# A change to a kernel

A Trainium2 kernel in raw Bass. Each change is traced through the code before it is run; then its result is given, and at the end why.

## The inputs

The reference program's inputs, by name, type and shape:

~~~text
x: float32 [1250, 512]
src: int32 [20000]
dst: int32 [20000]
edge_attr_4: float32 [20000, 4]
edge_attr_8: float32 [20000, 8]
L0_gnn_Wq: float32 [512, 512]
L0_gnn_Wk: float32 [512, 512]
L0_gnn_Wv: float32 [512, 512]
L0_gnn_Wo: float32 [512, 512]
L0_gnn_ln1_g: float32 [512]
L0_gnn_ln1_b: float32 [512]
L0_gnn_ln2_g: float32 [512]
L0_gnn_ln2_b: float32 [512]
L0_gnn_W1: float32 [512, 256]
L0_gnn_b1: float32 [256]
L0_gnn_W2: float32 [256, 512]
L0_gnn_b2: float32 [512]
L0_ffn_gate_w: float32 [8, 512]
L0_ffn_gate_b: float32 [8]
L0_ffn_w1: float32 [8, 512, 2048]
L0_ffn_b1: float32 [8, 2048]
L0_ffn_w2: float32 [8, 2048, 512]
L0_ffn_b2: float32 [8, 512]
L1_gnn_W_up0: float32 [128, 128]
L1_gnn_W_up1: float32 [128, 128]
L1_gnn_W_mlp1: float32 [8, 64]
L1_gnn_W_mlp2: float32 [64, 64]
L1_gnn_W_mlp3: float32 [64, 64]
L1_gnn_W_mlp4: float32 [64, 512]
L1_gnn_W_out0: float32 [256, 128]
L1_gnn_W_out1: float32 [256, 128]
L1_ffn_Wr_sp: float32 [512, 8]
L1_ffn_br_sp: float32 [8]
L1_ffn_Wr_fq: float32 [512, 8]
L1_ffn_br_fq: float32 [8]
L1_ffn_Ws1: float32 [512, 256]
L1_ffn_bs1: float32 [256]
L1_ffn_Ws2: float32 [256, 512]
L1_ffn_bs2: float32 [512]
L1_ffn_W1_sp: float32 [8, 512, 256]
L1_ffn_b1_sp: float32 [8, 256]
L1_ffn_W2_sp: float32 [8, 256, 512]
L1_ffn_b2_sp: float32 [8, 512]
L1_ffn_W1_fq: float32 [8, 512, 256]
L1_ffn_b1_fq: float32 [8, 256]
L1_ffn_W2_fq: float32 [8, 256, 512]
L1_ffn_b2_fq: float32 [8, 512]
~~~

## The kernel

This version passes the check below. Parts that the changes do not touch are left out, as marked.

~~~python
import math
from contextlib import ExitStack
import concourse.bass as bass
from concourse import mybir
F32 = mybir.dt.float32
F16 = mybir.dt.float16
F32R = mybir.dt.float32r
I32 = mybir.dt.int32
U32 = mybir.dt.uint32
ALU = mybir.AluOpType
ACT = mybir.ActivationFunctionType
X_AXIS = mybir.AxisListType.X
NODES, DIM, EDGES = 1250, 512, 20000
P = 125
TILES = NODES // P
KC = DIM // 128
HEADS, DK = 8, 64
EARLY = 6
RAW_TILES, RAW_HEADS, RESIDENT = 9, 5, 4
RAWS = RAW_HEADS * (RAW_TILES - 1) + RESIDENT
LANES, EPP = 128, 1
HALFB, BLOCKS, REGIONS, REGION, CRING = 64, 2 * TILES, 4, 1024, 12
EMAIN = EDGES // LANES
ETAIL = EDGES - EMAIN * LANES
ECOLS = EMAIN + 1
FILLS = 4
BATCH = 16
GROUP = LANES * EPP
GROUPS = (EDGES + BLOCKS * GROUP) // GROUP
GROUPS += GROUPS % 2
ETILES = GROUPS * EPP
SLOTS = ETILES * LANES
assert GROUPS % 4 == 0 and CRING % 4 == 0
# ... lines 34 to 39 stand in the diff
CAP0 = int(1.2 * NODES / EXPERTS)
ROWS0 = CAP0 + 1
# ... lines 42 to 60 left out
def gnn_moe_gnn_moe(nc, I, out):
# ... lines 62 to 66 left out
    def tile_in(stack, side="left"):
        return lambda name, shape, dt=F32: stack.enter_context(nc.sbuf_tensor(fresh(name), shape, dt, side=side))
    def bank_in(stack):
        return lambda name, shape, dt=F32: stack.enter_context(nc.psum_tensor(fresh(name), shape, dt))
    finished = []
    def sems_in(stack):
        def allocate(*names):
            handles = [nc.alloc_semaphore(name=fresh(n)) for n in names]
            stack.callback(finished.extend, handles)
            return handles
        return allocate
# ... lines 78 to 85 left out
    rec_dram = dram("rec_dram", (SLOTS, REC))
# ... lines 87 to 95 left out
    with top:
        sb = tile_in(top)
        X = sb("X", [P, TILES, DIM])
        FT = sb("FT", [128, KC, NODES])
        ident = sb("ident", [128, 128])
        ones = sb("ones", [128, 128])
        before = sb("before", [128, 128])
# ... lines 103 to 105 left out
        in_x = [X[:].rearrange("p t d -> p (t d)")[:, SLOT * u:SLOT * u + NODES] for u in range(4)]
        count = sb("count", [128, 128])
# ... lines 108 to 114 stand in the diff
                w_in = sems_in(st)("wq_in", "wk_in", "wv_in")
                consts, blanked, fill_ready, filled = sems_in(st)("consts_ready", "tails_blank", "fill_ready", "rec_filled")
                routed, hots_ready, totals, recs_ready, pos_ready = sems_in(st)(
                    "routed", "one_hots_ready", "totals_ready", "recs_ready", "positions_ready")
                scattered = sems_in(st)("recs_scattered0", "recs_scattered1")
                stats_done, root_done, applied, turned, turned_moved = sems_in(st)(
                    "ln_stats", "ln_root", "ln_applied", "x_turned", "turned_moved")
                done, moved, upper_moved, v_moved = sems_in(st)(
                    "product_done", "product_moved", "upper_moved", "values_moved")
                (v_done,) = sems_in(st)("values_done")
# ... lines 125 to 127 left out
                raw_moved = sems_in(st)("raw_moved_by_act", "raw_moved_by_dve")
# ... lines 129 to 137 left out
                EDGE_PARTS = [(0, 8), (8, 48), (48, ECOLS)]
                base, grp = sb("base", [LANES, BLOCKS]), sb("grp", [LANES, BLOCKS])
# ... lines 140 to 143 left out
                def flat_part(tile, part):
                    c0, c1 = EDGE_PARTS[part]
                    return tile[:, BLOCKS * c0:BLOCKS * c1]
                def part_of(tile, part):
                    c0, c1 = EDGE_PARTS[part]
                    return flat_part(tile, part).rearrange("p (b c) -> p b c", c=c1 - c0)
# ... lines 150 to 152 left out
                fill = sb("fill", [LANES, ETILES // FILLS, REC])
                stats, mv = sb("stats", [P, TILES, 6]), sb("mv", [P, TILES, 2])
                root, rstd = sb("root", [P, TILES]), sb("rstd", [P, TILES])
                HT, QT = FT, sb("QT", [128, 2, NODES])
                with ExitStack() as projecting:
                    W = [tile_in(projecting)(f"Wqkv{i}", [128, KC, DIM]) for i in range(3)]
                QS = [sb(f"QS{u}", [128, 2, RAW_HEADS, P], F32R) for u in range(3)]
                ps = pb("ps", [128, 8, 512])
                TOTALS = (6, 7)
                raw_ps = [ps[:P, 3 * r:3 * r + 3, :].rearrange("p b n -> p (b n)") for r in range(2)]
                QF = [QT[:].rearrange("p j n -> p (j n)")[:, RAW_HEADS * P * u:RAW_HEADS * P * (u + 1)]
                      .rearrange("p (h c) -> p h c", h=RAW_HEADS) for u in range(3)]
                PACED = 2 * BATCH
# ... lines 166 to 169 left out
                def raw_head(m):
                    return ((0, 2, 3, 4, 6) if m < RAWS - RESIDENT else (0, 2, 4, 6))[m % RAW_HEADS]
# ... lines 172 to 178 left out
                with nc.Block() as block:
                    @block.sync
                    def _(sp):
# ... lines 182 to 208 left out
                        def fetch_queries(k):
# ... lines 210 to 212 left out
                            for half in range(2):
                                mine = slice(DK * half, DK * (half + 1))
                                sp.dma_start(QF[k % 3][mine, 0:4], q_dram[:, 0:HEADS:2, P * tile:P * (tile + 1)]).then_inc(q_back[k % 3], 16)
# ... lines 216 to 218 left out
                        for m in range(RAWS - RESIDENT):
                            if m in (7, 12, 17):
                                fetch_queries(6 + (m - 7) // 5)
                            sp.wait_ge(raw_moved[m % 2], m // 2 + 1)
                            for p0, p1 in TILE_PARTS:
                                sp.dma_start(raw_dram[m, p0:p1, :], in_x[m % 4][p0:p1]).then_inc(raw_stored[m % 4], 16)
# ... lines 225 to 230 stand in the diff
                        nc.gpsimd.memset(dstI[:, EMAIN:], -1)
                        nc.gpsimd.memset(a4[:, EMAIN, :], 0.0)
# ... lines 233 to 239 left out
                        nc.gpsimd.iota(numbers[:], pattern=[[1, GROUPS]], base=0, channel_multiplier=0,
                                       allow_small_or_imprecise_dtypes=True)
                        nc.gpsimd.iota(count[:], pattern=[[1, 128]], base=0, channel_multiplier=0,
                                       allow_small_or_imprecise_dtypes=True)
                        nc.gpsimd.memset(zeros[:], 0.0).then_inc(consts, 1)
                        pool.wait_ge(consts, 1)
                        nc.gpsimd.affine_select(out=before[:], in_=before[:], compare_op=ALU.is_ge, fill=1.0,
                                                base=0, pattern=[[-1, 128]], channel_multiplier=1)
                        nc.gpsimd.affine_select(out=ident[:], in_=ident[:], compare_op=ALU.not_equal, fill=1.0,
                                                base=0, pattern=[[-1, 128]], channel_multiplier=1)
                        nc.gpsimd.affine_select(out=earlier[:], in_=earlier[:], compare_op=ALU.is_ge, fill=1.0,
                                                base=0, pattern=[[1, 128]], channel_multiplier=-1).then_inc(consts, 1)
# ... lines 252 to 259 left out
                        for c in range(ECOLS):
                            for part, (c0, c1) in enumerate(EDGE_PARTS):
# ... lines 262 to 264 left out
                            batch = c // BATCH
                            jobs_due = len(jobs) * (c - PACED) // (ECOLS - PACED)
                            if c > PACED and jobs_due > len(jobs) * (c - 1 - PACED) // (ECOLS - PACED):
                                pool.wait_ge(done, jobs_due)
                            if c % BATCH == 0 and batch >= 2:
                                pool.wait_ge(scattered[batch % 2], 16 * BATCH * (batch // 2))
# ... lines 271 to 276 stand in the diff
                    @block.vector
                    def _(dve):
# ... lines 279 to 287 left out
                        for b in range(BLOCKS):
                            last = nc.vector.tensor_scalar(ge[:, b, :], dst16[:], float(P * (b // 2) + HALFB * (b % 2)), None, ALU.is_ge)
# ... lines 290 to 361 left out
                        for m in range(KC * len(CHUNKS)):
# ... lines 363 to 365 left out
                            for half in range(2):
                                mine, others = slice(DK * half, DK * (half + 1)), slice(DK * (1 - half), DK * (2 - half))
                                last = nc.vector.tensor_tensor(KT[others, 2 * j + half, c0:c0 + cn], ps[mine, n % 8, 0:cn],
                                                               KT[mine, 2 * j + half, c0:c0 + cn].bitcast(F32), ALU.subtract)
# ... lines 370 to 377 left out
                        for m in range(1, RAWS, 2):
                            dve.wait_ge(raw_scored, m + 1)
                            if m >= 4:
                                dve.wait_ge(raw_stored[m % 4], 32 * (m // 4))
# ... lines 382 to 387 stand in the diff
                        pe.wait_ge(halves_ready, 1)
                        pe.wait_ge(hots_ready, len(EDGE_PARTS))
                        chunks = [(part, c, min(WIDE, c1 - c0 - c)) for part, (c0, c1) in enumerate(EDGE_PARTS) for c in range(0, c1 - c0, WIDE)]
                        chunks.sort(key=lambda chunk: -chunk[2])
                        for which, sums in enumerate((ones16, before16)):
                            for i, (part, c, cn) in enumerate(chunks):
                                last = nc.tensor.matmul(ps[:, TOTALS[which], 0:BLOCKS * WIDE].rearrange("p (b c) -> p b c", c=WIDE)[:, :, 0:cn],
# ... lines 395 to 415 left out
                        def project_values(t):
# ... lines 417 to 419 left out
                            last.then_inc(v_done, 1)
# ... lines 421 to 425 left out
                        pe.wait_ge(v_moved, AHEAD_V)
                        for m in range(RAWS):
                            k = m // RAW_HEADS
                            pe.wait_ge(q_split, k + 1)
                            if m >= 2:
                                pe.wait_ge(raw_moved[m % 2], m // 2)
# ... lines 432 to 437 left out
                            if m % 4 == 3 and t < TILES:
                                if t >= AHEAD_V + 2:
                                    pe.wait_ge(v_moved, t - 1)
                                project_values(t)
                    @block.scalar
                    def _(act):
# ... lines 444 to 465 left out
                        def move_values(t):
                            act.wait_ge(v_done, t + 1)
                            nc.scalar.activation(V[:, t, :], ps[:P, value_bank(t), :], ACT.Copy).then_inc(v_moved, 1)
# ... lines 469 to 480 left out
                        for m in range(0, RAWS, 2):
# ... lines 482 to 484 left out
                            nc.scalar.activation(in_x[m % 4], raw_ps[0][:, 0:NODES], ACT.Copy).then_inc(raw_moved[0], 1)
# ... lines 486 to 489 left out
        def layer_norm(src, dst, gain=None, shift=None, add_to=None, turned_to=None, chunks=None, pool_work=None):
            with ExitStack() as st:
                sb = tile_in(st)
                stats_done, root_done, steps, params, applied = sems_in(st)(
# ... lines 494 to 542 left out
        def turning(stack, src, dst, chunks, ready=None):
            chunks = chunks or [lambda t, k=k: src[:, t, 128 * k:128 * (k + 1)] for k in range(KC)]
            ps = bank_in(stack)("ps", [128, 4, 512])
# ... lines 546 to 563 left out
        def query_tiles(stack):
# ... lines 565 to 569 left out
            def stage(sp, i):
# ... lines 571 to 575 left out
            def split(pool, i, par):
# ... lines 577 to 587 left out
        def dense_params(stack, space):
            sems = sems_in(stack)("wo_in", "w1_in", "w2_in", "ln1_in", "ln2_in", "b2_in", "small_in")
            wo_in, w1_in, w2_in, ln1_in, ln2_in, b2_in, small_in = sems
            flat = space[:].rearrange("p t n -> p (t n)")
# ... lines 592 to 600 left out
            def load(sp):
# ... lines 602 to 608 left out
                sp.dma_start(b2, row(I["L0_gnn_b2"]).broadcast_to([P, DIM])).then_inc(b2_in, 16)
                sp.dma_start(W2, I["L0_gnn_W2"].rearrange("(k p) n -> p k n", p=128)).then_inc(w2_in, 16)
# ... lines 611 to 637 stand in the diff
                    with engine.Fori(0, SETS // AHEAD) as r:
                        for k in range(AHEAD):
                            body(AHEAD * r + k, k)
                    for g in range(SETS // AHEAD * AHEAD, SETS):
                        body(g, g % AHEAD)
# ... lines 643 to 660 stand in the diff
                            pool.sem_inc(granted, 1)
                        groups(pool, grant)
                        split(pool, 0, 0)
# ... lines 664 to 672 stand in the diff
                            step(nc.vector.tensor_copy(srcI[:, mine], RECS[:, mine, 0]))
                            nc.vector.tensor_scalar(parityI[:, mine], srcI[:, mine], 1, None, ALU.bitwise_and)
                            step(nc.vector.tensor_scalar(srcI[:, mine], srcI[:, mine], 1, None, ALU.arith_shift_right))
                            nc.vector.tensor_copy(RECS[:, mine, 0], srcI[:, mine])
                            step(nc.vector.scalar_tensor_tensor(out=key16[:, groups_of, :].rearrange("p g t -> p (g t)"),
                                                                in0=parityI[:, mine], scalar=float(HALFB), in1=RECS[:, mine, 1],
                                                                op0=ALU.mult, op1=ALU.add))
                        keys(0)
                        dve.wait_ge(numbered, 1)
                        def one_hots(g, k):
# ... lines 683 to 702 stand in the diff
                                spotI[0:1, SET * g:SET * (g + 1)], [mybir.EngineType.PE], min_val=0, max_val=(REGIONS - 1) * REGION,
                                skip_runtime_bounds_check_because="the table holds a block number masked to the regions, times their size")
                            pe.wait_ge(hot, g + 1)
                            for t in range(SET):
                                slot = (SET * g + t) % CRING
                                for c0, cn in PARTS:
                                    last = nc.tensor.matmul(ps[:, bass.ds(spots[t] + c0, cn)], ohD[:, g % AHEAD, :, t],
                                                            ohS[:, slot, c0:c0 + cn], start=False, stop=False, skip_group_check=True)
# ... lines 711 to 717 stand in the diff
                            rows = HALFB if half == 0 else P - HALFB
                            first = REGION * (b % REGIONS)
                            if b < BLOCKS - 1:
                                end = act.value_load(endI[0:1, b:b + 1], min_val=CRING, max_val=ETILES + CRING)
                                act.wait_ge(counted, end)
                            else:
                                act.wait_ge(counted, ETILES + CRING)
                            for odd in range(2):
                                nc.scalar.activation(masks(i)[HALFB * half:HALFB * half + rows, odd:NODES:2],
                                                     ps[HALFB * odd:HALFB * odd + rows, first:first + HALFN], ACT.Ln,
                                                     bias=least[HALFB * odd:HALFB * odd + rows, :], scale=4.0).then_inc(logged, 1)
                            if b + REGIONS < BLOCKS:
                                act.wait_ge(logged, 2 * (b + 1))
                                nc.scalar.activation(ps[:, first:first + HALFN], zeros[:, 0:1].to_broadcast([128, HALFN]),
                                                     ACT.Copy).then_inc(evicted, 1)
        def attend(KT, V, masks, T, QS, tiles_scored, q_split, stage, split, load_params):
            with ExitStack() as st:
                sb, pb = tile_in(st), bank_in(st)
# ... lines 736 to 738 left out
                spread, lifted, deepened = sems_in(st)("inverse_spread", "values_lifted", "mask_deepened")
                zeroed, x_back = sems_in(st)("rows_zeroed", "x_back")
                raw_in = sems_in(st)(*[f"raw_in{u}" for u in range(4)])
                S = sb("S", [P, 2, NODES])
# ... lines 743 to 768 left out
                with nc.Block() as block:
                    @block.sync
                    def _(sp):
# ... lines 772 to 782 left out
                        sp.wait_ge(masked, HEADS * EARLY)
# ... lines 784 to 796 left out
                    def _(pe):
# ... lines 798 to 831 left out
                        def step(r, par, h, earlier, after):
                            i = 2 * r + par
                            n = HEADS * i + h
                            if after >= 2 and n + 2 in scored_at:
                                pe.wait_ge(masked, older[n + 2] + 1)
                                scores(n + 2)
                            if earlier >= 2:
                                if h % 2 == 0:
                                    pe.wait_ge(copied, 2 * n)
                                if h == 2:
                                    pe.wait_ge(normed, i + 1)
                                values(par if h >= 2 else 1 - par, (h // 2 - 1) % PAIRS, h % 2)
                                if h == 1:
                                    spread_inverse(1 - par, i)
                            if after >= 1:
                                pe.wait_ge(copied, 2 * (n + 1))
                                pe.wait_ge(probs_ready, n + 2)
                                turn(n + 1)
# ... lines 850 to 855 left out
                        pe.wait_ge(copied, 2 * HEADS * TILES)
# ... lines 857 to 860 left out
                    def _(dve):
                        def deepen(i):
# ... lines 863 to 870 stand in the diff
                                dve.wait_ge(raw_in[raw_number[n] % 4], 32 * (raw_number[n] // 4))
                            nc.vector.tensor_tensor_reduce(
                                out=place_of[n], in0=score_ps[:P, 0:NODES] if n in scored_at else place_of[n],
                                in1=masks(2 * pairs - 2 + par),
# ... lines 875 to 891 left out
                        def step(r, par, h, earlier, after):
                            i = 2 * r + par
                            n = HEADS * i + h
                            if after >= 2:
                                if second_older.get(n + 2) is not None:
                                    dve.wait_ge(turned, 2 * (second_older[n + 2] + 1))
                                ahead = (HEADS * par + h + 2) // HEADS
                                mask(n + 2, ahead % 2, (h + 2) % HEADS, r + 1 + ahead // 2)
                            if h == 1 and earlier >= 2:
                                normalise(i - 1, 1 - par)
                            if after >= 1:
                                if earlier >= 3:
                                    dve.wait_ge(valued, pairs_before(r, par, h))
                                copy(n + 1, h + 1)
                            if h == 3 and i + 1 < TILES:
                                deepen(i + 1)
                            if h == HEADS - 1:
                                dve.wait_ge(probs_ready, n + 1)
                                nc.vector.reciprocal(rz[:], z[:, par, :]).then_inc(inverse, 1)
                                nc.vector.tensor_scalar(has[:], mx[:, par, h:h + 1], 1e20, None, ALU.is_lt).then_inc(inverse, 1)
# ... lines 912 to 918 stand in the diff
                        for r in range(TILES // 2):
                            two_tiles(r, step, r == 0, r == TILES // 2 - 1)
# ... lines 921 to 937 left out
                        def step(r, par, h, earlier, after):
                            n = 2 * HEADS * r + HEADS * par + h
                            if h == 1 and earlier >= 2:
                                lift(2 * r + par - 1, 1 - par)
                            if after >= 2:
                                ahead = (HEADS * par + h + 2) // HEADS
                                exp(n + 2, ahead % 2, (h + 2) % HEADS)
                            if after >= 1:
                                if earlier >= 3:
                                    act.wait_ge(valued, pairs_before(r, par, h))
                                copy(n + 1, h + 1)
# ... lines 949 to 954 left out
        def dense(N, probs, best, bestI, params, edge_work, sync_work, pool_work):
# ... lines 956 to 958 left out
            with ExitStack() as st:
                sb, pb = tile_in(st), bank_in(st)
# ... lines 961 to 966 left out
                mixed, stats1, root1, steps, normed1 = sems_in(st)("mixed", "stats1", "root1", "steps", "normed1")
# ... lines 968 to 1234 left out
        def edge_inputs(stack):
            sb = tile_in(stack)
            RECS = sb("RECS_mlp", [128, ETILES, REC])
            W1b, W2b, W3b = sb("W1b", [128, 4, 128]), sb("W2b", [128, 128]), sb("W3b", [128, 128])
            blank, loaded = sems_in(stack)("mlp_blank", "mlp_loaded")
# ... lines 1240 to 1247 left out
            def load(sp):
                sp.dma_start(RECS[:], rec_dram.rearrange("(p c) w -> p c w", p=128)).then_inc(loaded, 16)
                sp.wait_ge(blank, 1)
                for tile in range(8):
                    half = tile % 2
                    sp.dma_start(W1b[REC * tile + 8:REC * (tile + 1), tile // 2, EHID * half:EHID * (half + 1)], I["L1_gnn_W_mlp1"]).then_inc(loaded, 16)
                for half in range(2):
                    mine = slice(EHID * half, EHID * (half + 1))
                    sp.dma_start(W2b[mine, mine], I["L1_gnn_W_mlp2"]).then_inc(loaded, 16)
                    sp.dma_start(W3b[mine, mine], I["L1_gnn_W_mlp3"]).then_inc(loaded, 16)
            def turn_first(pe, x, bank):
                pe.wait_ge(loaded, 16 * 13)
# ... lines 1260 to 1274 left out
        def edge_layers(stack, inputs, banks):
            RECS, W, done, out, fT, h1 = inputs
# ... lines 1277 to 1281 left out
            def where(step):
                r, rest = divmod(step, 8)
                stage, x = divmod(rest, 2)
# ... lines 1285 to 1287 left out
            def on_pe(pe, step):
                r, stage, x, batch, cols = where(step)
                if batch >= ECHUNKS:
                    return
                pe.wait_ge(out[x], 4 * r + stage)
# ... lines 1293 to 1305 left out
            def on_act(act, step):
                r, stage, x, batch, cols = where(step)
                if batch >= ECHUNKS:
                    return
                act.wait_ge(done[x], 4 * r + stage + 1)
                if stage == 0:
                    used = REC * cols // 64
                    nc.scalar.activation(fT[0:used, x, :], banks[x][0:used, 0:128], ACT.Copy).then_inc(out[x], 1)
                else:
# ... lines 1315 to 1317 left out
                    nc.scalar.activation(dst, banks[x][:, 0:cols], ACT.Silu, scale=scales[stage - 1]).then_inc(out[x], 1)
# ... lines 1319 to 1326 left out
        def place_choices(N, best, bestI, weight, slot_in, slot_out, sync_work, load_rows, edges):
            with ExitStack() as st:
                sb, pb = tile_in(st), bank_in(st)
                steps, numbered, w8_ready, turned, first_out, second_out, compared, ranked = sems_in(st)(
# ... lines 1331 to 1345 left out
                base, node, nodeF = (sb("base", [P, TILES, 2]), sb("node", [P, TILES, 2], I32),
                                     sb("nodeF", [P, TILES, 2]))
                place, kept = sb("place", [P, TILES, 2]), sb("kept", [P, TILES, 2])
                ps = pb("ps", [128, 2, 2048])
# ... lines 1350 to 1354 left out
                with nc.Block() as block:
# ... lines 1356 to 1364 left out
                    def _(pool):
# ... lines 1366 to 1370 left out
                        nc.gpsimd.iota(node[:], pattern=[[P, TILES], [NODES, 2]], base=EXPERTS * ROWS0,
                                       channel_multiplier=1).then_inc(numbered, 1)
# ... lines 1373 to 1389 left out
                    def _(dve):
# ... lines 1391 to 1408 left out
                        dve.wait_ge(numbered, 1)
# ... lines 1410 to 1535 left out
        def experts0(first, hidden_stored):
            with ExitStack() as st:
                sb, pb = tile_in(st), bank_in(st)
# ... lines 1539 to 1553 left out
                flat = FT[:].rearrange("p k n -> p (k n)")
# ... lines 1555 to 1701 left out
        def send_rows(stack, picks, turn_ps, up_ps):
# ... lines 1703 to 1708 left out
            W = sb("Wup", [128, 2, MUL])
# ... lines 1710 to 1811 left out
        def messages(MSG, picks):
            BATCH = 8
# ... lines 1814 to 1817 left out
            with ExitStack() as st:
                sb, pb = tile_in(st), bank_in(st)
                RECS = sb("RECS", [128, ETILES, REC])
                (recs_loaded,) = sems_in(st)("recs_loaded")
                (listed,) = sems_in(st)("blocks_listed")
                arrived = sems_in(st)(*[f"rows_arrived{t}" for t in range(BATCH)])
# ... lines 1824 to 1851 left out
                with nc.Block() as block:
                    @block.sync
                    def _(sp):
                        load_mix(sp)
                        first_added(sp)
                        sp.dma_start(RECS[:], rec_dram.rearrange("(p c) w -> p c w", p=128)).then_inc(recs_loaded, 16)
                        for half in range(2):
                            sp.dma_start(W4[EHID * half:EHID * (half + 1), :], I["L1_gnn_W_mlp4"]).then_inc(w_loaded, 16)
                        for c in range(ECHUNKS):
                            if c == 2:
                                store_rows(sp)
                            if c >= 2:
                                sp.wait_ge(weighed, BATCH // 2 * (c - 1))
# ... lines 1865 to 1867 left out
                    def _(pool):
                        nc.gpsimd.iota(lane[:], pattern=[[1, HALFB]], base=0, channel_multiplier=0,
                                       allow_small_or_imprecise_dtypes=True).then_inc(numbered, 1)
                        pool.sem_inc(products, BATCH)
# ... lines 1872 to 1874 left out
                        def gather(g, par, tiles):
                            nc.gpsimd.tensor_copy(idx[:, par, 0:tiles], srcI[:, bass.ds(BATCH * g, tiles)]).then_inc(idx_ready, 1)
                            pool.wait_ge(idx_ready, g + 2)
                            pool.sem_inc(tick, 1)
                            for t in range(tiles):
                                pool.wait_ge(products, BATCH * g + t + 1)
# ... lines 1881 to 1887 left out
                    def _(pe):
                        def weigh(g, par, pair):
                            if pair == 0:
                                pe.wait_ge(h3_in[par], 16 * (g // 2 + 1) if isinstance(g, int) else 8 * g + 16 - 8 * par)
                            pe.wait_ge(products, BATCH * g + 2 * pair + BATCH - 2)
# ... lines 1893 to 1917 left out
                        def work(g, par, tiles):
                            for t in range(tiles):
# ... lines 1920 to 1926 left out
                                pe.wait_ge(products, n + 1 + BATCH)
                                pe.wait_ge(weighted, n + 1 + BATCH)
# ... lines 1929 to 1932 left out
                    def _(act):
                        def work(g, par, tiles):
                            act.wait_ge(one_hots, g + 1)
                            act.sem_inc(tick, 1)
                            for t in range(tiles):
                                act.wait_ge(summed, BATCH * g + t + 1 + BATCH - OHY)
# ... lines 1939 to 1944 left out
                        nc.scalar.activation(MSG[:, CLEARED_BY_DVE + 4:, :], zeros[:].unsqueeze(1).to_broadcast(rest), ACT.Copy
                                             ).then_inc(cleared, 1)
                        mix_on_act(act)
                        act.wait_ge(recs_loaded, 16)
                        rounds(act, work)
                    @block.vector
                    def _(dve):
                        def take_sums(g1, bank):
                            block = dve.value_load(blocks_of[0:1, bass.ds(g1, 1)], min_val=0, max_val=BLOCKS - 1)
                            dve.wait_ge(summed, g1 + BATCH - LAG + 1)
# ... lines 1955 to 1966 left out
                        def between(t):
                            if t < 2:
                                first = CLEARED_BY_DVE + 2 * t
                                nc.vector.memset(MSG[:, first:first + 2, :], 0.0).then_inc(cleared, 1)
                            elif t == LATE:
                                dve.wait_ge(recs_loaded, 16)
                                nc.vector.tensor_copy(srcI[:], RECS[:, :, 0]).then_inc(idx_ready, 1)
# ... lines 1974 to 1983 left out
                            elif t == LATE + 2:
                                dve.wait_ge(numbered, 1)
# ... lines 1986 to 1988 left out
                        dve.wait_ge(cleared, 3)
                        dve.wait_ge(listed, 1)
                        dve.sem_inc(summed, BATCH)
                        dve.sem_inc(weighted, BATCH)
                        dve.sem_inc(taken, 1)
                        def work(g, par, tiles):
                            for t in range(tiles):
                                n = BATCH * g + t
                                dve.wait_ge(summed, n + BATCH + 1 - SUMS)
                                dve.wait_ge(weighed, BATCH // 2 * g + t // 2 + 1)
# ... lines 1999 to 2007 left out
                                if t == 0 and next_size(g):
                                    dve.wait_ge(weighted, BATCH * g + BATCH)
# ... lines 2010 to 2014 left out
        def tail(MSG, N, top_of, slots, expertI, load_bank, load_biases):
# ... lines 2016 to 2018 left out
            with ExitStack() as st:
                sb, pb = tile_in(st), bank_in(st)
                wout_in, wg_in, ws1_in, ws2_in, bs2_in = sems_in(st)("wout_in", "wg_in", "ws1_in", "ws2_in", "bs2_in")
                bias_turned, bias_ready = sems_in(st)("bias_turned", "bias_ready")
                turned_m, moved_m, mixed, added, stats_done, root_done, steps, scaled = sems_in(st)(
# ... lines 2024 to 2030 left out
                W = sb("Wout", [128, 4, MUL])
# ... lines 2032 to 2048 left out
                pairs = [(((1, 0), (0, 3)), 0)] + [(((0, i), (1, 1 + i)), 2) for i in range(3)]
                jobs = [(m, c0, cn) for c0, cn in CHUNKS for m in range(2)]
                PLACE = 2
                with nc.Block() as block:
# ... lines 2053 to 2068 left out
                    def _(pool):
# ... lines 2070 to 2074 left out
                        nc.gpsimd.iota(rev[:], pattern=[[-1, EXPERTS]], base=EXPERTS, channel_multiplier=0,
                                       allow_small_or_imprecise_dtypes=True).then_inc(reversed_ready, 1)
# ... lines 2077 to 2087 left out
                    def _(pe):
# ... lines 2089 to 2173 left out
                        flat = oh[:].rearrange("p n e -> p (n e)")
                        nc.tensor.matmul(turn_ps[:P, 0:TOTALS], before[:P, :P], flat, start=True, stop=True)
                        nc.tensor.matmul(gate_ps[:P, 0:TOTALS], ones[:P, :P], flat, start=True, stop=True).then_inc(totals, 1)
# ... lines 2177 to 2306 left out
        def bank_weights(stack, bank, up=None):
# ... lines 2308 to 2310 left out
            (loaded,) = sems_in(stack)("bank_loaded_" + bank)
            def load(sp, experts=(0, EXPERTS)):
                mine = slice(*experts)
                sp.dma_start(up[:, mine], I["L1_ffn_W1_" + bank][mine].rearrange("e (k p) n -> p e k n", p=128)
                             ).then_inc(loaded, 16)
                sp.dma_start(down[:, mine], I["L1_ffn_W2_" + bank][mine].rearrange("e (k p) n -> p e k n", p=128)
                             ).then_inc(loaded, 16)
# ... lines 2318 to 2338 left out
        def experts1(expertI, first, space, N_rows, slots_of_second, biases, picks, result):
# ... lines 2340 to 2343 left out
            with ExitStack() as st:
                sb, pb = tile_in(st), bank_in(st)
# ... lines 2346 to 2360 left out
                flat = FT[:].rearrange("p k n -> p (k n)")
# ... lines 2362 to 2368 left out
                with nc.Block() as block:
# ... lines 2370 to 2429 left out
                    def _(pe):
# ... lines 2431 to 2438 left out
                        def up(n):
                            W, _, loaded = resident[n // TT1]
                            if n % TT1 == 0:
                                pe.wait_ge(loaded, 32 if n == 0 else 32 * EXPERTS)
# ... lines 2443 to 2459 left out
                        def down(n):
                            W = resident[n // TT1][1]
# ... lines 2462 to 2531 left out
        first_params = ExitStack()
        with ExitStack() as attention:
            sb1 = tile_in(attention)
# ... lines 2535 to 2541 stand in the diff
            def masks(i):
# ... lines 2543 to 2549 stand in the diff
            best, bestI = sb1("best", [P, TILES, 8]), sb1("bestI", [P, TILES, 8], U32)
            weight = sb1("weight", [P, TILES, 2])
            slot_in, slot_out = sb1("slot_in", [P, TILES, 2], I32), sb1("slot_out", [128, TILES, 2], I32)
            with ExitStack() as first:
                weights_of_first, load_first_weights, load_first_rows = first_weights(first)
                with ExitStack() as routing:
                    sb2 = tile_in(routing)
# ... lines 2557 to 2559 left out
                    first_params.close()
# ... lines 2561 to 2597 left out
~~~

## The check

Each version is built for the chip and then run in the instruction-level simulator with its race detector on. The run must end, and the outputs must be finite and agree with the reference within bounds. A version can fail by a data race, a semaphore race, a deadlock, NaN or inf, wrong values, a read of memory that it has not written, or a refusal by the build. The simulator fills memory that was never written with NaN and refuses most reads of bytes that still belong to an earlier tile.

## Change 1, to the kernel above

~~~diff
--- before.py
+++ after.py
@@ -34,6 +34,9 @@
 EHID = 64
 ECHUNKS = -(-ETILES // 8)
 REC = 16
+EARLY_SETS = 12
+RECS_PARTS = ((0, 4 * EARLY_SETS), (4 * EARLY_SETS, ETILES))
+SET, WIDEN, KEYS = 4, 626, 2 * HALFB
 EPS = 1e-5
 CHUNKS = [(0, 512), (512, 512), (1024, NODES - 1024)]
 EXPERTS = 8
@@ -108,7 +111,7 @@
         tiny = sb("tiny", [128, 1])
         blockI = sb("blockI", [128, GROUPS + 1], I32)
         low = sb("low", [128, GROUPS])
-        def front(KT, V, turnI, spotI, endI):
+        def front(KT, V, turnI, spotI, endI, records, keys_by_tile, nodes16, loaded, numbered):
             with ExitStack() as st:
                 sb, pb = tile_in(st), bank_in(st)
                 dst_in, src_in, attr_in, x_in = sems_in(st)("dst_in", "src_in", "attr_in", "x_in")
@@ -225,6 +228,12 @@
                         sp.wait_ge(x_stored, 32)
                         for u in range(4):
                             sp.wait_ge(raw_stored[u], 32 * (RAWS // 4 - 1))
+                        sp.wait_ge(v_done, TILES)
+                        for b in range(2):
+                            sp.wait_ge(scattered[b], 16 * sum(1 for c in range(ECOLS) if c // BATCH % 2 == b))
+                        for part, (c0, c1) in enumerate(RECS_PARTS):
+                            sp.dma_start(records[:, c0:c1, :], rec_dram.rearrange("(p c) w -> p c w", p=128)[:, c0:c1, :]
+                                         ).then_inc(loaded[part], 16)
                     @block.gpsimd
                     def _(pool):
                         nc.gpsimd.memset(srcI[:, EMAIN:], 0)
@@ -271,6 +280,11 @@
                             pool.indirect_dma_start(
                                 out=rec_dram, out_offset=bass.IndirectOffsetOnAxis(ap=pos[0:rows_of, c:c + 1], axis=0),
                                 in_=recs[0:rows_of, c, :], in_offset=None).then_inc(scattered[batch % 2], 16)
+                        pool.wait_ge(v_done, TILES)
+                        nc.gpsimd.iota(keys_by_tile, pattern=[[1, KEYS], [0, SET]], base=0, channel_multiplier=0,
+                                       allow_small_or_imprecise_dtypes=True)
+                        nc.gpsimd.iota(nodes16, pattern=[[1, WIDEN]], base=0, channel_multiplier=0,
+                                       allow_small_or_imprecise_dtypes=True).then_inc(numbered, 1)
                         for b in range(2):
                             mine = sum(1 for c in range(ECOLS) if c // BATCH % 2 == b)
                             pool.wait_ge(scattered[b], 16 * mine)
@@ -382,6 +396,9 @@
                             nc.vector.tensor_copy(in_x[m % 4], raw_ps[1][:, 0:NODES]).then_inc(raw_moved[1], 1)
                             if m in (7, 11, 17, 21, 27, 31):
                                 split_lower(m // 5 + 2)
+                        dve.wait_ge(raw_moved[0], RAWS // 2)
+                        dve.wait_ge(v_moved, TILES)
+                        nc.vector.memset(ps[:], 0.0)
                     @block.tensor
                     def _(pe):
                         pe.wait_ge(consts, 2)
@@ -611,27 +628,18 @@
                 sp.dma_start(g2, row(I["L0_gnn_ln2_g"]).broadcast_to([P, DIM])).then_inc(ln2_in, 16)
                 sp.dma_start(s2, row(I["L0_gnn_ln2_b"]).broadcast_to([P, DIM])).then_inc(ln2_in, 16)
             return sems, (Wo, W1, W2, g1, s1, g2, s2, b2, braw, Wraw, biasB), load
-        def count_edges(masks, stage, split, turnI, spotI, endI):
+        def count_edges(masks, stage, split, turnI, spotI, endI, RECS, keys_by_tile, nodes16, loaded, numbered):
             HALFN = NODES // 2
-            WIDEN = 626
             PARTS = [(0, 512), (512, HALFN - 512)]
-            SET = 4
             AHEAD, SETS = CRING // SET, GROUPS // SET
-            EARLY_ROUNDS = 4
             with ExitStack() as st:
                 sb, pb = tile_in(st), bank_in(st)
-                RECS = sb("recs_in", [128, ETILES, REC])
-                PARTS_OF_RECS = ((0, SET * AHEAD * EARLY_ROUNDS), (SET * AHEAD * EARLY_ROUNDS, ETILES))
-                loaded = sems_in(st)("recs_loaded0", "recs_loaded1")
-                numbered, cleared, steps, hot, counted, logged, evicted = sems_in(st)(
-                    "nodes_numbered", "cleared", "steps", "one_hots_ready", "counted", "logged",
-                    "evicted")
+                steps, hot, counted, logged, evicted, least_set = sems_in(st)(
+                    "steps", "one_hots_ready", "counted", "logged", "evicted", "least_set")
                 (granted,) = sems_in(st)("region_granted")
-                nodes16 = sb("nodes16", [128, WIDEN], F16)
                 srcI, parityI = sb("srcI", [128, ETILES], I32), sb("parityI", [128, ETILES], I32)
                 key16 = sb("key16", [128, GROUPS, EPP], F16)
                 ohS, ohD = sb("ohS", [128, CRING, WIDEN], F16), sb("ohD", [128, CRING // SET, 2 * HALFB, SET], F16)
-                keys_by_tile = sb("keys_by_tile", [128, 2 * HALFB, SET], F16)
                 least = sb("least", [128, 1])
                 ps = pb("ps", [128, REGIONS * REGION])
                 def groups(engine, body):
@@ -643,18 +651,11 @@
                 with nc.Block() as block:
                     @block.sync
                     def _(sp):
-                        for part, (c0, c1) in enumerate(PARTS_OF_RECS):
-                            sp.dma_start(RECS[:, c0:c1, :], rec_dram.rearrange("(p c) w -> p c w", p=128)[:, c0:c1, :]
-                                         ).then_inc(loaded[part], 16)
                         sp.wait_ge(loaded[1], 16)
                         stage(sp, 0)
                     @block.gpsimd
                     def _(pool):
-                        nc.gpsimd.memset(least[:], 2.0 ** -60)
-                        nc.gpsimd.iota(keys_by_tile[:], pattern=[[1, 2 * HALFB], [0, SET]], base=0, channel_multiplier=0,
-                                       allow_small_or_imprecise_dtypes=True)
-                        nc.gpsimd.iota(nodes16[:], pattern=[[1, WIDEN]], base=0, channel_multiplier=0,
-                                       allow_small_or_imprecise_dtypes=True).then_inc(numbered, 1)
+                        nc.gpsimd.memset(least[:], 2.0 ** -60).then_inc(least_set, 1)
                         def grant(g, k):
                             turn = pool.value_load(turnI[0:1, bass.ds(SET * g + SET, 1)], min_val=1, max_val=BLOCKS)
                             pool.wait_ge(evicted, turn)
@@ -664,9 +665,8 @@
                     @block.vector
                     def _(dve):
                         step = Chain(dve, steps)
-                        nc.vector.memset(ps[:], 0.0).then_inc(cleared, 1)
                         def keys(part):
-                            c0, c1 = PARTS_OF_RECS[part]
+                            c0, c1 = RECS_PARTS[part]
                             mine, groups_of = slice(c0, c1), slice(c0 // EPP, c1 // EPP)
                             dve.wait_ge(loaded[part], 16)
                             nc.vector.tensor_tensor(RECS[:, mine, 1], RECS[:, mine, 1], low[:, groups_of], ALU.subtract)
@@ -683,20 +683,22 @@
                             n = SET * g
                             dve.wait_ge(granted, g + 1)
                             dve.wait_ge(counted, n + SET)
-                            nc.vector.tensor_tensor(ohD[:, k], keys_by_tile[:],
+                            nc.vector.tensor_tensor(ohD[:, k], keys_by_tile,
                                                     key16[:, n:n + SET, :].rearrange("p a t -> p (a t)")
                                                     .unsqueeze(1).to_broadcast([128, 2 * HALFB, SET]), ALU.is_equal)
                             for t in range(SET):
-                                last = nc.vector.tensor_scalar(ohS[:, SET * k + t, :], nodes16[:], RECS[:, n + t, 0:1],
+                                last = nc.vector.tensor_scalar(ohS[:, SET * k + t, :], nodes16, RECS[:, n + t, 0:1],
                                                                None, ALU.is_equal)
                             last.then_inc(hot, 1)
                         for g in range(SETS):
-                            if g == AHEAD * EARLY_ROUNDS:
+                            if g == EARLY_SETS:
                                 keys(1)
                             one_hots(g, g % AHEAD)
+                        dve.wait_ge(logged, 4)
+                        step(nc.vector.scalar_tensor_tensor(out=masks(0), in0=masks(0), scalar=2.5e28, in1=masks(0),
+                                                            op0=ALU.mult, op1=ALU.min))
                     @block.tensor
                     def _(pe):
-                        pe.wait_ge(cleared, 1)
                         pe.sem_inc(counted, CRING)
                         for g in range(SETS):
                             _, spots = nc.values_load_multi_w_load_instructions(
@@ -711,7 +713,7 @@
                             last.then_inc(counted, SET)
                     @block.scalar
                     def _(act):
-                        act.wait_ge(numbered, 1)
+                        act.wait_ge(least_set, 1)
                         act.sem_inc(evicted, REGIONS)
                         for b in range(BLOCKS):
                             i, half = b // 2, b % 2
@@ -863,8 +865,8 @@
                             nc.vector.scalar_tensor_tensor(out=masks(i), in0=masks(i), scalar=2.5e28, in1=masks(i),
                                                            op0=ALU.mult, op1=ALU.min).then_inc(deepened, 1)
                         def mask(n, par, h, pairs):
-                            if h == 0:
-                                dve.wait_ge(deepened, 2 * pairs - 1 + par)
+                            if h == 0 and n:
+                                dve.wait_ge(deepened, n // HEADS)
                             if n in scored_at:
                                 dve.wait_ge(scored, scored_at[n])
                             elif raw_number[n] >= RESIDENT:
@@ -912,7 +914,6 @@
                                 dve.wait_ge(inverse, 3 * i + 2)
                                 nc.vector.tensor_scalar(rz_wide[:], rz[:].unsqueeze(2).to_broadcast([P, HEADS, DK]),
                                                         has[:], None, ALU.mult).then_inc(inverse, 1)
-                        deepen(0)
                         mask(0, 0, 0, 1)
                         mask(1, 0, 1, 1)
                         copy(0, 0)
@@ -2535,7 +2536,13 @@
             KT, V = sb1("KT", [128, HEADS, NODES], F32R), sb1("V", [P, TILES, DIM])
             turnI, spotI = sb1("turnI", [128, GROUPS + 1], I32), sb1("spotI", [128, GROUPS], I32)
             endI = sb1("endI", [128, BLOCKS], I32)
-            front(KT, V, turnI, spotI, endI)
+            flat = FT[:].rearrange("p k n -> p (k n)")
+            marks_at, nodes_at = ETILES * REC, ETILES * REC + KEYS * SET // 2
+            records = flat[:, 0:ETILES * REC].rearrange("p (t w) -> p t w", w=REC)
+            keys_by_tile = flat[:, marks_at:nodes_at].bitcast(F16).rearrange("p (k t) -> p k t", t=SET)
+            nodes16 = flat[:, nodes_at:nodes_at + WIDEN // 2].bitcast(F16)
+            recs_loaded, (numbered,) = sems_in(attention)("recs_loaded0", "recs_loaded1"), sems_in(attention)("nodes_numbered")
+            front(KT, V, turnI, spotI, endI, records, keys_by_tile, nodes16, recs_loaded, numbered)
             recycle()
             early_masks = tile_in(first_params, side="right")("early_masks", [128, EARLY, NODES])
             late_masks = sb1("late_masks", [P, TILES - EARLY, NODES])
@@ -2543,7 +2550,7 @@
                 return early_masks[:P, i, :] if i < EARLY else late_masks[:, i - EARLY, :]
             *params, load_params = dense_params(first_params, early_masks)
             QS, tiles_scored, q_split, stage, split = query_tiles(attention)
-            count_edges(masks, stage, split, turnI, spotI, endI)
+            count_edges(masks, stage, split, turnI, spotI, endI, records, keys_by_tile, nodes16, recs_loaded, numbered)
             attend(KT, V, masks, FT, QS, tiles_scored, q_split, stage, split, load_params)
         with ExitStack() as moe:
             sb1 = tile_in(moe)
~~~

### Trace

1. Hunks, in order.
- H1: constants `EARLY_SETS = 12`, `RECS_PARTS`, `SET, WIDEN, KEYS = 4, 626, 128`.
- H2: `front` gains `records`, `keys_by_tile`, `nodes16`, `loaded`, `numbered`.
- H3: the sync queue of `front` waits on `v_done` and `scattered`, then loads `rec_dram` into `records` (`loaded[0..1]`).
- H4: GpSimd in `front` waits on `v_done`, runs two iotas, raises `numbered`.
- H5: VectorE in `front` waits on `raw_moved[0]` and `v_moved`, then zeroes all 8 banks of the `ps` of `front`.
- H6: `count_edges` drops its own `RECS`, `nodes16`, `keys_by_tile` and `cleared`, and adds `least_set`.
- H7: the loads and iotas leave `count_edges`; the `least` memset raises `least_set`.
- H8: the memset of the `ps` of `count_edges` goes.
- H9: operands renamed, `keys(1)` at `EARLY_SETS`, `masks(0)` deepened after `logged >= 4`, `pe.wait_ge(cleared, 1)` removed.
- H10: ScalarE waits on `least_set` in place of `numbered`.
- H11, H12: the `deepened` wait in `attend` changes and `deepen(0)` goes.
- H13: the three views are carved out of `FT`; their semaphores live in `attention`.

2. Sizes. `GROUPS = (20000 + 20*128) // 128 = 176`, even, so `ETILES = 176` and `SETS = 44`. The old split was `SET * AHEAD * EARLY_ROUNDS = 4*3*4 = 48`; the new one is `4 * 12 = 48`, and `keys(1)` comes at g = 12 in both. `flat` has 4*1250 = 5000 fp32 columns. `records` takes 0..2816. `keys_by_tile` takes 2816..3072, which is 256 fp32 or 512 fp16 = 128 × 4. `nodes16` takes 3072..3385, which is 313 fp32 or 626 fp16. The ranges are disjoint and end below 5000. SBUF use falls, so no space sum is needed.

3. Overwriting `FT` inside `front`. `HT, QT = FT, ...` makes `FT` the transposed input of the projections. Are all its readers finished before H3 and H4 write? `project_values` ends in `last.then_inc(v_done, 1)`. It is called in the `for m in range(RAWS)` loop, after the Q/K jobs. The Trainium skill, page "TensorE: Matmul & The Clock Gate", states that matmuls start and end in program order. So `v_done >= 10` covers every earlier TensorE read of `FT`. The bodies of the raw-score matmuls are left out; the printed names point to `QS` and `KT`. The DMA writes 0..2816 and the iotas write 2816..3385, so these two never meet.

4. Reading `rec_dram` in H3. `EMAIN = 156`, `ECOLS = 157`, batches 0..9. Even batches hold 5*16 = 80 columns, so the wait is 1280. Odd batches hold 4*16 + 13 = 77 columns, so the wait is 1232. These are the full final counts, the same as the GpSimd waits with `16 * mine`, so no partial sum of increments meets them. The fill DMAs (`filled`) write `rec_dram` too; their waits lie in lines left out. GpSimd waits on `v_done` before its final `scattered` waits. TensorE needs no later GpSimd work in the printed lines, so no cycle shows.

5. The memset in H5. `RAWS = 5*8 + 4 = 44`. ScalarE moves m = 0, 2, …, 42, which is 22 increments of `raw_moved[0]`, and `RAWS // 2 = 22` matches. `v_moved >= 10` covers all `move_values` reads. VectorE itself waited `raw_scored >= 44` at m = 43, which closes the TensorE writes. What remains is its neighbour, the m = 43 `tensor_copy` out of `raw_ps[1]` (banks 3..5), with no wait on `raw_moved[1]`. This is a write after a read on one queue. VectorE's queue is strict FIFO, and the measured same-engine hazard concerns read after write. The risk stays small, though no line closes it.

6. Who writes the bytes that `count_edges` accumulates into? The memset in H5 names the tile from `ps = pb("ps", [128, 8, 512])`, allocated under the `ExitStack` of `front` and released when `front` returns. `count_edges` allocates `ps = pb("ps", [128, REGIONS * REGION])`. `bank_in` passes the name through `fresh(name)`, so this is a different tensor. It is 4096 fp32, 16 KiB per partition, the same physical banks. H8 removed its only opening write, `nc.vector.memset(ps[:], 0.0).then_inc(cleared, 1)`.

7. First accesses of the new `ps`. At g = 0, t = 0 TensorE issues `matmul(ps[:, bass.ds(spots[t] + c0, cn)], ..., start=False, stop=False)`. The Trainium skill, page "PSUM — Partial Sum Buffer", says such a matmul adds to the element where the written-bit is set. It also says VectorE writes leave the bits alone. The matmuls of `front` left bits set on the columns they wrote, unless a later first matmul cleared that bank. For example, `ps[mine, n % 8, 0:cn]` and the value banks span these columns. So the first matmul adds onto 512 columns whose last writer was the tile of `front`. The only other write to the new `ps`, the ScalarE `ACT.Copy` of zeros, comes after block b has been logged. It serves b + 4, so it does not help regions 0..3 on first use. On the chip those bytes hold 0.0 and the sum would be right. The simulator refuses a read of bytes still belonging to an earlier tile, and the accumulation reads exactly such bytes. If the fresh tile counted as NaN-filled instead, the accumulation would read NaN. The bytes were written, only under the earlier tile, so the refusal fits better. This happens on every schedule.

8. Waits lost with the removed blocks. `cleared` goes with the memset. `act.wait_ge(numbered, 1)` formerly covered `least`; `least_set` now covers it directly. `dve.wait_ge(numbered, 1)` and `loaded[part]` remain. They were allocated in `attention`, and `finished` receives them only when that stack closes. What `recycle()` does is left out. `records`, `keys_by_tile` and `nodes16` are views of `FT`, which lives in `top`, so their bytes keep one owner across both functions.

9. Deepening `masks(0)`. Blocks b = 0 and 1 each raise `logged` twice, from one ScalarE queue, so 4 means tile 0 is complete. ScalarE goes on with `masks(1)` and later tiles, which are other bytes. In `attend`, `deepen(i + 1)` at h = 3 now gives counts 1..9 for tiles 1..9. `mask` for n = 8 waits 1, n = 40 waits 5, n = 72 waits 9, all matching. For n = 0 the block boundary and the `step` wait order the write. `attend` reuses `FT` as `T` only in a later block.

10. Weighing. Steps 2 to 4, 8 and 9 close. Step 5 leaves a possible write after read on one queue, earlier in the run but unlikely to be reported. Step 7 is certain: the first non-starting matmul of `count_edges` accumulates onto PSUM bytes last written under the released tile of `front`. The forecast is a refused read of another tile's data, with NaN as the second reading.

Verdict before the run: it reads memory that it has not written, or goes out of bounds (chance of passing: 14 in 100).

### Result

The version failed with a data race.

~~~text
RaceCondition: Single-core race (core 0)
WRITE(ps) without proper synchronization with prior op READ(ps) which is DVE instruction #179, but this WRITE is only synchronized with DVE instructions through #178.
Prior Instruction I-1127 : DVE TensorCopy wait:S[raw_stored3]>=320 out=[dt.float32@X_set+3840:[[5120, 125], [1, 1250]]] in=[dt.float32@ps_set+1536:[[4096, 125], [1, 1250]]]  update:S[raw_moved_by_dve]++1
Current Instruction I-1130 : DVE Memset wait:S[values_moved]>=10 out=[dt.float32@ps_set:[[4096, 128], [1, 4096]]] mode=Const constant=0 
~~~

## Why change 1 failed

Another version passed the same check. Against the failing version (the hunks that bear on the fault; 4 others are left out):

~~~diff
--- before.py
+++ after.py
@@ -396,7 +395,8 @@
                             nc.vector.tensor_copy(in_x[m % 4], raw_ps[1][:, 0:NODES]).then_inc(raw_moved[1], 1)
                             if m in (7, 11, 17, 21, 27, 31):
                                 split_lower(m // 5 + 2)
-                        dve.wait_ge(raw_moved[0], RAWS // 2)
+                        for by in raw_moved:
+                            dve.wait_ge(by, RAWS // 2)
                         dve.wait_ge(v_moved, TILES)
                         nc.vector.memset(ps[:], 0.0)
                     @block.tensor
@@ -641,7 +641,7 @@
                 key16 = sb("key16", [128, GROUPS, EPP], F16)
                 ohS, ohD = sb("ohS", [128, CRING, WIDEN], F16), sb("ohD", [128, CRING // SET, 2 * HALFB, SET], F16)
                 least = sb("least", [128, 1])
-                ps = pb("ps", [128, REGIONS * REGION])
+                ps = banks[:].rearrange("p b n -> p (b n)")
                 def groups(engine, body):
                     with engine.Fori(0, SETS // AHEAD) as r:
                         for k in range(AHEAD):
@@ -2542,7 +2542,9 @@
             keys_by_tile = flat[:, marks_at:nodes_at].bitcast(F16).rearrange("p (k t) -> p k t", t=SET)
             nodes16 = flat[:, nodes_at:nodes_at + WIDEN // 2].bitcast(F16)
             recs_loaded, (numbered,) = sems_in(attention)("recs_loaded0", "recs_loaded1"), sems_in(attention)("nodes_numbered")
-            front(KT, V, turnI, spotI, endI, records, keys_by_tile, nodes16, recs_loaded, numbered)
+            counting = ExitStack()
+            banks = bank_in(counting)("ps", [128, 8, 512])
+            front(KT, V, turnI, spotI, endI, records, keys_by_tile, nodes16, recs_loaded, numbered, banks)
             recycle()
             early_masks = tile_in(first_params, side="right")("early_masks", [128, EARLY, NODES])
             late_masks = sb1("late_masks", [P, TILES - EARLY, NODES])
~~~

The change appends `dve.wait_ge(raw_moved[0], RAWS // 2)`, `dve.wait_ge(v_moved, TILES)` and `nc.vector.memset(ps[:], 0.0)` to VectorE's queue in `front`. In the loop above, m = 43 issues `tensor_copy(in_x[m % 4], raw_ps[1][:, 0:NODES])`, which reads `ps` from column 1536 (bank 3) after `raw_stored[3] >= 32 * 10 = 320`: this is I-1127. The memset I-1130 writes all 4096 columns. Its two waits count ScalarE's copies; neither waits on `raw_moved[1]`, which only the completion of I-1127 brings to 22.

The rule comes from the message: the write is synchronized with DVE instructions through #178 and the read is #179, so a place later in the same queue does not order a write after a read. Before the change the memset opened the next block, `count_edges`, behind the block boundary.

The repair, `for by in raw_moved: dve.wait_ge(by, RAWS // 2)`, waits for all 22 odd-m copies to complete, a true cure.

Harm on a chip is unclear. The Trainium skill, page "VectorE: DVE Perf Modes", measures stale data for same-engine read after write.

The second suspected fault, a fresh `ps` never zeroed under its own name, is absent from the passing version: `count_edges` takes its `ps` from `banks`, and `front` is handed the same `banks`. Its failure alone is not run.

The trace in hindsight. Step 5 found the pair, then set it aside: "The risk stays small, though no line closes it", and step 10 called it "unlikely to be reported". It assumed that a strict FIFO queue orders the completion of a read against the next write, and that an unmeasured hazard is one the detector ignores. To the detector, FIFO alone does not order the completion of a read on VectorE against VectorE's next write. The printed code showed the gap: the copy ends in `.then_inc(raw_moved[1], 1)` and no wait on that semaphore stands before the memset. The detector judges ordering, not timing, so an unordered pair is reported on every schedule, and `front` runs before `count_edges`. It therefore ranked above step 7.

Step 7's concern is likely real, since the passing version shares one tile, but "certain" was too strong; it is not run. Step 3's claim that the names point to `KT` and `QS` rests on omitted lines. The counts 176, 48, 1280, 1232, 44 and 22 hold.

To carry over. When a memset or other write is added at the end of an engine's queue, list every earlier reader of those bytes, that engine's own last instruction included, and find a wait, an explicit drain or a block boundary that covers each reader's completion. A pair with none of these ranks by its place in the run, ahead of faults in later blocks.
